# A change to a kernel

A Trainium2 kernel in raw Bass. Each change is traced through the code before it is run; then its result is given, and at the end why.

## The inputs

From the reference program:

~~~python
kernel_name = 'mk_metaformer_d4_conv_nhwc768_r4_90e6b5'
~~~

The reference program's inputs, by name, type and shape:

~~~text
x: float32 [1, 16, 16, 192]
L0_conv_wq: float32 [12, 16, 192]
L0_conv_bq: float32 [12, 16]
L0_conv_wk: float32 [12, 16, 192]
L0_conv_bk: float32 [12, 16]
L0_conv_wv: float32 [12, 16, 192]
L0_conv_bv: float32 [12, 16]
L0_conv_rel_pos_h: float32 [31, 16]
L0_conv_rel_pos_w: float32 [31, 16]
L0_conv_proj_w: float32 [192, 192]
L0_conv_proj_b: float32 [192]
L0_ffn_Wg: float32 [192, 8]
L0_ffn_W1: float32 [8, 192, 768]
L0_ffn_b1: float32 [8, 768]
L0_ffn_W2: float32 [8, 768, 192]
L0_ffn_b2: float32 [8, 192]
L1_conv_qkv_w: float32 [192, 576]
L1_conv_qkv_b: float32 [576]
L1_conv_proj_w: float32 [192, 192]
L1_conv_proj_b: float32 [192]
L1_conv_rel_pos_h: float32 [63, 16]
L1_conv_rel_pos_w: float32 [63, 16]
L1_ffn_Wr: float32 [192, 8]
L1_ffn_br: float32 [8]
L1_ffn_Wfc: float32 [8, 192, 768]
L1_ffn_bfc: float32 [8, 768]
L1_ffn_Wproj: float32 [8, 768, 192]
L1_ffn_bproj: float32 [8, 192]
L2_conv_qkv_w: float32 [192, 576]
L2_conv_qkv_b: float32 [576]
L2_conv_proj_w: float32 [192, 192]
L2_conv_proj_b: float32 [192]
L2_conv_rel_pos_h: float32 [63, 16]
L2_conv_rel_pos_w: float32 [63, 16]
L2_ffn_ln1_w: float32 [192]
L2_ffn_ln2_w: float32 [192]
L2_ffn_c_attn_w: float32 [576, 192]
L2_ffn_c_proj_w: float32 [192, 192]
L2_ffn_w_g: float32 [8, 192]
L2_ffn_c_fc: float32 [8, 192, 768]
L2_ffn_c_proj_e: float32 [8, 768, 192]
L3_conv_gate_w: float32 [8, 192]
L3_conv_w1: float32 [8, 768, 192]
L3_conv_b1: float32 [8, 768]
L3_conv_w2: float32 [8, 192, 768]
L3_conv_b2: float32 [8, 192]
L3_conv_ws1: float32 [768, 192]
L3_conv_bs1: float32 [768]
L3_conv_ws2: float32 [192, 768]
L3_conv_bs2: float32 [192]
L3_ffn_Wg_s: float32 [1, 192, 384]
L3_ffn_Wu_s: float32 [1, 192, 384]
L3_ffn_Wd_s: float32 [1, 384, 192]
L3_ffn_Wg_r: float32 [8, 192, 384]
L3_ffn_Wu_r: float32 [8, 192, 384]
L3_ffn_Wd_r: float32 [8, 384, 192]
L3_ffn_W_router: float32 [192, 8]
L3_ffn_expert_bias: float32 [8]
~~~

## The kernel

This version passes the check below. Parts that the changes do not touch are left out, as marked.

~~~python
from contextlib import ExitStack
import concourse.bass as bass
from concourse import mybir
F32 = mybir.dt.float32
F32R = mybir.dt.float32r
BF16 = mybir.dt.bfloat16
U32 = mybir.dt.uint32
ALU = mybir.AluOpType
ACT = mybir.ActivationFunctionType
AX = mybir.AxisListType
P = 128
SIDE = 16
T = SIDE * SIDE
TT = T // P
C = 192
KC = 2
CH = C // KC
CR = C - P
NH = 12
HD = C // NH
SLOT = 64
PAIRS = NH // 2
GROUPS = NH // 4
# ... lines 24 to 27 left out
E = 8
HB = 3
# ... lines 30 to 33 left out
CONST = {}
# ... lines 35 to 40 left out
ATTN = (dict(rel=True, eps=1e-6), dict(rel=True, eps=1e-6), dict(rel=True, eps=1e-6), dict(rel=False, eps=1e-5))
MOE = (
# ... lines 43 to 45 left out
    dict(n=9, act="gelu", b=True, rbias=False, over_all=False, cap=False, eps=1e-6),
# ... lines 47 to 53 stand in the diff
GROUP_KINDS = (("static",) * 2 + ("dynamic",) * 4, ("static",) * 2 + ("dynamic",) * 4, ("static",) * 4,
               ("shared",) * 2 + ("static",) * 2 + ("dynamic",) * 4, ("shared",) * 2 + ("static",) * 2 + ("dynamic",) * 4)
GROUP0 = [sum(len(kinds) for kinds in GROUP_KINDS[:m]) for m in range(6)]
SHARED = [kinds.count("shared") for kinds in GROUP_KINDS]
ROUTED = [len(kinds) - SHARED[m] for m, kinds in enumerate(GROUP_KINDS)]
ROUTED0 = [sum(ROUTED[:m]) for m in range(6)]
# ... lines 60 to 66 stand in the diff
CENTRED = (True, True, True, False, False)
FUNC = {"relu": ACT.Relu, "gelu_tanh": ACT.Gelu_apprx_tanh, "gelu": ACT.Gelu, "glu": ACT.Silu}
BLOCKS = (("attn", 0), ("moe", 0), ("attn", 1), ("moe", 1), ("attn", 2), ("attn", 3), ("moe", 2), ("moe", 3), ("moe", 4))
LN_WEIGHT = {("attn", 3): 0, ("moe", 2): 1}
LN_OF = {(kind, n): TT * (k + (2 if k >= BLOCKS.index(("attn", 3)) else 1)) for k, (kind, n) in enumerate(BLOCKS)}
def metaformer_kernel(nc, a, out):
    ctx = ExitStack()
    with ctx:
        def sb(name, shape, dt=F32):
            return ctx.enter_context(nc.sbuf_tensor(name, shape, dt))
        def sem(name):
            return ctx.enter_context(nc.semaphore(name))
        x = sb("x", [P, TT, C])
        tln = sb("tln", [P, TT, C])
        stats = {eps: sb(f"stats_{name}", [P, TT, 9]) for name, eps in (("a", 1e-6), ("b", 1e-5))}
# ... lines 82 to 95 stand in the diff
        qTs = stage1[0:CH, 0:512].rearrange("p (c t) -> p c t", c=KC)
        relall = stage1[:, 512:2000].rearrange("p (t r n) -> p t r n", t=TT, r=RELS)
# ... lines 98 to 116 stand in the diff
        v_st = sb("v_st", [P, TT, NH, 32])
# ... lines 118 to 122 left out
        xdT = qT[:, :, :].rearrange("p a t -> p (a t)").rearrange("p (c s) -> p c s", c=KC)
        comb = kT[:, :, :].rearrange("p a t -> p (a t)").rearrange("p (t s) -> p t s", t=TT)
        silu_g = q_st[:, 0].rearrange("p n s -> p (n s)")[:, 0:HB * P]
        disp = sb("disp", [P, TT, USED], F32R)
        xn_hi, xn_lo = sb("xn_hi", [P, TT, 2 * P], F32R), sb("xn_lo", [P, TT, 2 * P], F32R)
# ... lines 128 to 130 left out
        ylast = sb("ylast", [P, C])
# ... lines 132 to 138 stand in the diff
        many = sb("many", [E, E])
# ... lines 140 to 144 left out
        expl = sb("expl", [P, TT, E])
# ... lines 146 to 152 stand in the diff
        rden = sb("rden", [P, TT])
# ... lines 154 to 162 left out
        begun = sb("begun", [1, 16, E])
# ... lines 164 to 170 stand in the diff
        B_S, B_PT, B_O, B_PROJ = ((6, 7), (0, 1)), (2, 3), (4, 5, 4), (6, 7)
        B_LN, B_WARM, B_B1T = (7, 6), 0, 5
        B_HP, B_HT, B_TAIL, B_SUM = ((0, 1), (2, 3)), (5, 6), 7, 4
        B_XD, B_LAST, B_COUNT = (0, 1), (2, 3), 5
# ... lines 175 to 178 left out
        w1_in = [sem(f"expert_pair_w1_in{p}") for p in range(4)]
        w2_in = [sem(f"expert_pair_w2_in{p}") for p in range(4)]
        b1_in, b1_out, b1_row_in, lnm_in = sem("b1_in"), sem("b1_rows_out"), sem("b1_rows_in"), sem("lnm_in")
        sh_w1_in, sh_w2_in = sem("shared_w1_in"), sem("shared_w2_in")
# ... lines 183 to 188 left out
        var_ready, rstd_ready, xn_ready = sem("var_ready"), sem("rstd_ready"), sem("xn_ready")
# ... lines 190 to 196 left out
        v_psum, v_ready = sem("v_psum"), sem("v_ready")
# ... lines 198 to 203 left out
        o_psum, o_ready = sem("o_psum"), sem("o_ready")
# ... lines 205 to 210 stand in the diff
        blocks_ready, begun_psum, owner_ready = sem("overflow_blocks_ready"), sem("first_blocks_psum"), sem("block_owners_ready")
        ylast_clear, b2_in, tail_ready = sem("last_rows_cleared"), sem("b2_in"), sem("gate_columns_ready")
        xn_hi_ready, xn_lo_ready = sem("xn_high_ready"), sem("xn_low_ready")
# ... lines 214 to 216 left out
        xd_psum, xd_act, xd_dve = sem("static_tokens_psum"), sem("static_tokens_act"), sem("static_tokens_dve")
        xd2_psum, xd2_act, xd2_dve = sem("dynamic_tokens_psum"), sem("dynamic_tokens_act"), sem("dynamic_tokens_dve")
        w1c_act, w1c_pool, w1c_dve = sem("block_w1_copied_act"), sem("block_w1_copied_pool"), sem("block_w1_copied_dve")
        w2c_act, w2c_pool, w2c_dve = sem("block_w2_copied_act"), sem("block_w2_copied_pool"), sem("block_w2_copied_dve")
        hp_psum, hp_ready = sem("hidden_psum"), sem("hidden_ready")
# ... lines 222 to 226 left out
        def ln_bank(t, rows):
# ... lines 228 to 235 stand in the diff
            return bank[B_O[(g + 1) % 2]][:, T:2 * T]
        def head_rows(h):
            return slice(h * SLOT, (h + 1) * SLOT)
        def kT_copies(n, by_act):
# ... lines 240 to 251 stand in the diff
# ... lines 252 to 274 left out
        def _(sp):
            def load_w1(m, p):
# ... lines 277 to 284 left out
                else:
                    sp.dma_start(rw1[:, pair, 0:768], w[pair, :, 0:768].rearrange("e p n -> p e n")).then_inc(w1_in[p], 16)
                    if m == 4:
# ... lines 288 to 312 stand in the diff
                if i:
                    sp.dma_start(wqkv[0:CH, i % 2], a[f"A{i}_wqkv"]).then_inc(aw_in[i], 16)
# ... lines 315 to 342 left out
            for kind, n in BLOCKS:
                if kind == "attn":
# ... lines 345 to 362 left out
                    if n < 3:
                        for p in range(2 if n else 0, 4):
# ... lines 365 to 370 stand in the diff
# ... lines 371 to 373 left out
                elif n < 2:
# ... lines 375 to 377 left out
                    if n == 0:
# ... lines 379 to 382 left out
                        sp.dma_start(lnm[0:CR, 1:2], a["lnw"][P - CH:CH, 1, 1:2], allow_slow_non_contiguous=True).then_inc(lnm_in, 16)
                        sp.dma_start(lnm[CR:P, 1:2], a["lnw"][P - CH:CH, 1, 1:2], allow_slow_non_contiguous=True).then_inc(lnm_in, 16)
                    done = DYN0[n + 1]
# ... lines 386 to 394 stand in the diff
# ... lines 395 to 422 left out
        def _(pool):
            def ln(n):
                pool.wait_ge(var_ready, TT * (n + 1))
                pool.tensor_tensor(rstd[:, :], moments[:, :, 1], minus_half[:, :], ALU.pow).then_inc(rstd_ready, 1)
# ... lines 427 to 446 left out
            def attn(n):
                for t in range(TT if n == 0 else 0):
                    pool.wait_ge(rel_in[t], 16)
# ... lines 450 to 458 stand in the diff
# ... lines 459 to 466 left out
            def slot_tables():
# ... lines 468 to 472 left out
                pool.tensor_scalar(many[:, :], consts[0:E, CONST["iota"]], 32.0, None, ALU.mult).then_inc(tables_ready, 1)
                for k in range(4):
                    pool.wait_ge(tables_ready, tables + 1 + k)
# ... lines 476 to 492 stand in the diff
# ... lines 493 to 507 left out
                def w1_copy(d):
                    if d:
                        pool.wait_ge(hp_psum, 2 * (GROUP0[m] + SHARED[m] + STATIC_GROUPS + d))
# ... lines 511 to 517 stand in the diff
# ... lines 518 to 533 left out
# ... lines 534 to 539 stand in the diff
            for kind, n in BLOCKS:
# ... lines 541 to 553 left out
        def _(act):
            def x_transposed(k, weight):
                kind, n = BLOCKS[k]
                act.wait_ge(xT_psum, TT * k + 1)
# ... lines 558 to 565 stand in the diff
                    ins = act.activation(xT[0:rows, :, 0:P], ln_bank(0, rows), ACT.Copy)
                ins.then_inc(xT_act, 1)
            def attn(n):
# ... lines 569 to 612 left out
                def turned(p):
                    act.wait_ge(pT_psum, n * PAIRS + p + 1)
                    act.activation(pT[:, p % 3, 0].rearrange("p h t -> p (h t)"), bank[B_PT[0]][:, :], ACT.Copy).then_inc(pT_act, 1)
                exps(0)
                exps(1)
# ... lines 618 to 639 stand in the diff
                n1, n2 = w1_width(m), a[f"M{m}_w2"].shape[2]
# ... lines 641 to 662 stand in the diff
                                   scale=rstd[:, t:t + 1] if CENTRED[m] and not cfg["rbias"] else 1.0).then_inc(expl_ready, 1)
# ... lines 664 to 682 left out
                def w1_copy(d):
                    if d:
                        act.wait_ge(hp_psum, 2 * (GROUP0[m] + sh + STATIC_GROUPS + d))
# ... lines 686 to 692 stand in the diff
# ... lines 693 to 733 left out
            for k, (kind, n) in enumerate(BLOCKS):
# ... lines 735 to 737 left out
                else:
# ... lines 739 to 746 stand in the diff
                if k == 0:
                    pe.wait_ge(ident_in, 16)
# ... lines 749 to 758 stand in the diff
# ... lines 759 to 762 left out
            def attn(n, k):
# ... lines 764 to 912 left out
                def scales(g):
# ... lines 914 to 921 stand in the diff
                        ins = pe.matmul(scales_bank(g)[:, t * P:(t + 1) * P], rwide[:, (GROUPS * n + g) % 2, t, :], ident, start=True, stop=True)
# ... lines 923 to 933 stand in the diff
# ... lines 934 to 951 left out
            def moe(m, k):
# ... lines 953 to 962 left out
                def router():
                    pe.wait_ge(mw_in[m], {0: 16, 1: 48, 2: 48, 3: 16, 4: 48}[m])
                    for t in range(TT):
# ... lines 966 to 969 left out
                        for c in range(KC):
                            rows = (P, CR)[c]
                            ins = pe.matmul(tail[:, RT + t * E:RT + (t + 1) * E], xT[0:rows, c, t * P:(t + 1) * P],
# ... lines 973 to 980 stand in the diff
# ... lines 981 to 990 left out
                def static_tokens():
# ... lines 992 to 994 left out
                    for t in range(TT):
                        pe.wait_ge(disp_ready, TT * m + t + 1)
                        for c in range(KC):
# ... lines 998 to 1004 stand in the diff
                def dynamic_tokens():
                    pe.wait_ge(glu_ready if glu else hp_ready, sh + 1 if glu else 2 * (GROUP0[m] + sh) + 2)
                    for t in range(TT):
# ... lines 1008 to 1014 stand in the diff
                def used(r, n):
                    return n - 1 if r == ROUTED[m] - 1 and not cfg["cap"] else n
                def up(g):
                    at = GROUP0[m] + g
                    kind, n = GROUP_KINDS[m][g], tiles(m, g)
# ... lines 1020 to 1031 stand in the diff
                        d = DYN0[m] + r - STATIC_GROUPS
                        if r == STATIC_GROUPS:
                            pe.wait_ge(xd2_act, OPEN[m] + 1)
                            pe.wait_ge(xd2_dve, OPEN[m] + 1)
# ... lines 1036 to 1070 stand in the diff
                    at = GROUP0[m] + g
# ... lines 1072 to 1159 left out
                for r in range(ROUTED[m]):
# ... lines 1161 to 1164 left out
                        add(r - 1)
# ... lines 1166 to 1171 stand in the diff
                    nln += 1
# ... lines 1173 to 1176 left out
        def _(dve):
            own = [0]
            def then(ins):
                own[0] += 1
# ... lines 1181 to 1187 stand in the diff
                    then(dve.bn_stats(stats[eps][:, t, 0:6], src[:, t, :]))
# ... lines 1189 to 1197 stand in the diff
                        dve.tensor_scalar(dst[:, t, 0:C], src[:, t, :], moments[:, t, 0:1], None, ALU.subtract).then_inc(xn_ready, 1)
                    return
                dve.wait_ge(rstd_ready, n + 1)
                for t in range(TT):
                    dve.tensor_scalar(dst[:, t, 0:C], src[:, t, :], moments[:, t, 0:1], rstd[:, t:t + 1], ALU.subtract, ALU.mult)\
                        .then_inc(xn_ready, 1)
            def x_transposed(k, weight):
                kind, n = BLOCKS[k]
                dve.wait_ge(xT_psum, TT * (k + 1))
# ... lines 1207 to 1214 stand in the diff
                    ins = dve.tensor_copy(xT[0:rows, :, P:T], ln_bank(1, rows))
                ins.then_inc(xT_dve, 1)
            def attn(n):
# ... lines 1218 to 1326 left out
                def scaled(g):
                    dve.wait_ge(scale_ready, GROUPS * n + g + 1)
                    dve.wait_ge(o_psum, GROUPS * n + g + 1)
# ... lines 1330 to 1339 stand in the diff
# ... lines 1340 to 1362 left out
            def moe(m):
                cfg = MOE[m]
                glu, sh, w, cap = cfg["act"] == "glu", SHARED[m], width(m), cfg["cap"]
# ... lines 1366 to 1386 stand in the diff
                if cfg["rbias"]:
# ... lines 1388 to 1427 left out
                def gate():
# ... lines 1429 to 1442 left out
                    if not cap:
                        then(dve.scalar_tensor_tensor(g2[:, :], csum[:, :], 1.0, rden[:, :], ALU.subtract, ALU.mult))
                        then(dve.scalar_tensor_tensor(g21[:, :], csum[:, :], 2.0, rden[:, :], ALU.subtract, ALU.mult))
# ... lines 1446 to 1454 stand in the diff
                    dve.wait_ge(begun_psum, OPEN[m] + 1)
# ... lines 1456 to 1484 left out
                def w1_copy(d, i):
                    if d:
                        dve.wait_ge(hp_psum, 2 * (GROUP0[m] + sh + STATIC_GROUPS + d))
# ... lines 1488 to 1494 stand in the diff
# ... lines 1495 to 1503 left out
                def combine_turned(r):
                    for t in range(TT):
                        dve.wait_ge(combT_psum, TT * (ROUTED0[m] + r) + t + 1)
                        dve.tensor_copy(combT[:, r % 2, t * P:(t + 1) * P], bank[B_HT[t]][:, CT]).then_inc(combT_ready, 1)
# ... lines 1508 to 1529 left out
                else:
# ... lines 1531 to 1541 left out
# ... lines 1542 to 1552 stand in the diff
# ... lines 1553 to 1580 left out
                for t in range(TT):
# ... lines 1582 to 1585 left out
                    else:
                        then(ins)
# ... lines 1588 to 1594 stand in the diff
            dve.wait_ge(x_in, 16)
            nln, at = 0, None
            for k, (kind, n) in enumerate(BLOCKS):
                if (kind, n) == ("attn", 3):
                    ln(nln, x, 1e-5, tln, src_at=at)
                    nln += 1
                    dve.wait_ge(xn_ready, 2 * nln)
                    ln(nln, tln, 1e-5)
# ... lines 1603 to 1609 stand in the diff
                at = (attn if kind == "attn" else moe)(n)
# ... lines 1611 to 1697 left out
~~~

## The check

Each version is built for the chip and then run in the instruction-level simulator with its race detector on. The run must end, and the outputs must be finite and agree with the reference within bounds. A version can fail by a data race, a semaphore race, a deadlock, NaN or inf, wrong values, a read of memory that it has not written, or a refusal by the build. The simulator fills memory that was never written with NaN and refuses most reads of bytes that still belong to an earlier tile. The race detector takes semaphore waits and drains, with what follows from them, as order. Queue order serves between TensorE's matmuls and transposes, except in the row-tile case below; on another engine it does not order a compute instruction's write after an earlier compute instruction's read, whatever the distance. It also counts as data races, when nothing orders them, two engines on one PSUM bank and 32-partition quadrant, reads included; two matmuls from different row tiles of one tiling mode into one bank and quadrant; and two Pool instructions in which different Q7 cores both read or both write the same 16 partitions, the cores being counted from each operand's start partition. A wait on an engine's compute instruction covers its earlier compute instructions. Most reads of SBUF or PSUM bytes last written under another tensor's name are refused, padding included.

## Change 1, to the kernel above

~~~diff
--- before.py
+++ after.py
@@ -47,7 +47,6 @@
     dict(n=9, act="glu", b=False, rbias=True, over_all=False, cap=False, eps=1e-5),
 )
 CHUNKS = 2 * HB
-ROWS = (P, CR + 1)
 SLOTS = 3 * T
 EARLY = SLOTS - 2 * T
 USED = SLOTS - 32
@@ -60,7 +59,11 @@
 DYN0 = [sum(kinds.count("dynamic") for kinds in GROUP_KINDS[:m]) for m in range(6)]
 OPEN = (0, 1, None, 2, 3)
 BIAS = (0, 1, None, 2, None)
-W1_LOADS = (2, 4, 8, 10, 15)
+BIASED = (0, 1, 3)
+W1_LOADS = (3, 6, 10, 13, 18)
+BIAS_PARTS = 3
+W1_WIDTH = 768 + 384
+BIAS_AT = slice(W1_WIDTH, W1_WIDTH + 384 // 2)
 STATIC_GROUPS = 2
 SUMS_OF = 1 + TT
 WARM_LN, WARM_ROUTER = 3, 4
@@ -82,14 +85,15 @@
         moments = sb("moments", [P, TT, 2])
         minus_half = sb("minus_half", [P, TT])
         rstd = sb("rstd", [P, TT])
-        xn = sb("xn", [P, TT, C + 1])
+        xn = sb("xn", [P, TT, C])
+        scaled_xn = sb("scaled_xn", [P, TT, C])
         xT = sb("xT", [P, KC, T])
         consts = sb("consts", [P, CONST_W])
         ident = consts[:, CONST["ident"]]
         warm = sb("warm", [P, T])
-        rw1 = sb("rw1", [P, E, KC * 768])
+        rw1 = sb("rw1", [P, E, BIAS_AT.stop])
         rw2 = sb("rw2", [P, E, CHUNKS * C])
-        sw1 = sb("sw1", [P, 4, KC * 768])
+        sw1 = sb("sw1", [P, 4, BIAS_AT.stop])
         sw2 = sb("sw2", [P, 4, CHUNKS * C])
         stage1 = sw1[:, :, :].rearrange("p k n -> p (k n)")
         stage2 = sw2[:, :, :].rearrange("p k n -> p (k n)")
@@ -98,19 +102,21 @@
         rel = stage1[:, 2000:2768].rearrange("p (t a r n) -> p t a r n", t=TT, a=2, r=SIDE)
         rwide = stage1[:, 2768:3280].rearrange("p (g t r) -> p g t r", g=2, t=TT)
         probs = stage1[:, 3280:5328].rearrange("p (q h t k) -> p q h t k", q=2, h=2, t=TT)
-        oT = stage1[:, 5328:6096].rearrange("p (g t) -> p g t", g=GROUPS)
+        oT = stage1[:, 512:1280].rearrange("p (g t) -> p g t", g=GROUPS)
         pT = stage2[:, 0:3072].rearrange("p (q t h k) -> p q t h k", q=3, t=TT, h=2)
         rscale = stage2[:, 3072:3584].rearrange("p (g t) -> p g t", g=2)
         xb = stage2[:, 3584:3968].rearrange("p (t c) -> p t c", t=TT)
         bq4 = stage2[:, 3968:4160]
-        b1 = stage2[:, 4416:4416 + 3 * 9 * CHUNKS].rearrange("p (i n) -> p i n", i=3)
+        b1 = sb("b1", [P, 3, 9 * CHUNKS])
+        b1_rest = sb("b1_rest", [P, 3, 9 * CHUNKS])
+        b1_parts = sb("b1_parts", [P, BIAS_PARTS, 3, 9 * CHUNKS], BF16)
         wqkv = sb("wqkv", [P, 2, KC, 3 * C])
         wproj = sb("wproj", [P, 2, GROUPS, C])
         bqkv = sb("bqkv", [P, 3 * C])
         bproj = sb("bproj", [P, C])
         bq_col = sb("bq_col", [CH, 3, KC])
         reltab = sb("reltab", [CH, RELH])
-        shw1 = wqkv[:, :, :, :].rearrange("p i c n -> p (i c n)")[:, 0:KC * 768]
+        shw1 = wqkv[:, :, :, :].rearrange("p i c n -> p (i c n)")[:, 0:BIAS_AT.stop]
         shw2 = wproj[:, :, :, :].rearrange("p i g n -> p (i g n)")
         q_st = sb("q_st", [P, TT, NH, SLOT])
         k_st = sb("k_st", [P, TT, NH, SLOT])
@@ -132,7 +138,8 @@
         combT = sb("combT", [P, 2, T])
         wr = sb("wr", [P, 5, KC, E])
         rbias = sb("rbias", [P, 2, TT, E])
-        b1T = sb("b1T", [9 * CHUNKS, 3, P])
+        b1T = sb("b1T", [9 * CHUNKS, BIAS_PARTS, P], BF16)
+        one_rows = sb("one_rows", [P, P], BF16)
         lnw = sb("lnw", [CH, 2, KC])
         lnm = sb("lnm", [P, KC])
         later = sb("later", [P, SLOTS - EARLY])
@@ -146,7 +153,7 @@
         hits = sb("hits", [P, TT, 2, E])
         first = hits[:, :, 0]
         sel = sb("sel", [P, TT, E], BF16)
-        counting = sb("counting", [P, 2, P], BF16)
+        counting = sb("counting", [P, 3, P], BF16)
         chosen = sb("chosen", [P, TT, E])
         den = sb("den", [P, TT])
         csum = sb("csum", [P, TT])
@@ -164,7 +171,7 @@
         owner = sb("owner", [1, 16], U32)
         gates = sb("gates", [P, TT, E + 1])
         scratch = nc.dram_tensor("rel_scratch", [3, T, RELW], F32, kind="Internal").ap()
-        b1_rows = nc.dram_tensor("b1_rows", [3, 9 * CHUNKS, P], F32, kind="Internal").ap()
+        b1_rows = nc.dram_tensor("b1_rows", [3, BIAS_PARTS, 9 * CHUNKS, P], BF16, kind="Internal").ap()
         bank = [ctx.enter_context(nc.psum_tensor(f"bank{i}", [P, 512], F32)) for i in range(8)]
         B_QT0, B_QK, B_REL, B_V = (0, 2), (1, 2), (3, 4, 5, 6), (7, 5, 5, 5)
         B_KT, B_QT_FIRST, B_QT_SECOND, B_QT_REST = (0, 1, 2), 3, (0, 1), 4
@@ -205,6 +212,8 @@
         proj_psum = sem("proj_psum")
         tables_ready, pad_ready, thirds_ready = sem("slot_tables_ready"), sem("weight_rows_cleared"), sem("lnm_cleared")
         b1T_psum, b1T_ready = sem("b1T_psum"), sem("b1T_ready")
+        b1_clear = sem("b1_unused_columns_cleared")
+        b1_split, one_rows_ready, scaled_ready = sem("b1_parts_ready"), sem("one_rows_ready"), sem("scaled_tokens_ready")
         r_psum, negm_ready, expl_ready = sem("router_psum"), sem("neg_logit_max_ready"), sem("exp_logits_ready")
         sel_ready, pos_psum, gates_ready = sem("selection_ready"), sem("positions_psum"), sem("gates_ready")
         counting_ready, count_psum = sem("counting_tables_ready"), sem("counts_psum")
@@ -228,8 +237,9 @@
             return bank[B_LN[t]][0:rows, 0:KC * P].rearrange("p (k n) -> p k n", k=KC)
         def keys_of(n, t):
             return (t + 1) * P if n == 3 else T
-        def b1_row(m, e, e_end):
-            return b1_rows[BIAS[m]:BIAS[m] + 1, e * CHUNKS:e_end * CHUNKS, :].rearrange("a (e c) n -> a e (c n)", c=CHUNKS)
+        def b1_row(m, b, e, e_end):
+            rows = b1_rows[BIAS[m], :, e * CHUNKS:e_end * CHUNKS, :]
+            return rows.rearrange("p (e b c) n -> p b e (c n)", b=2, c=HB)[:, b]
         def scores_bank(p, h):
             return bank[B_S[p % 2][h]][:, :].rearrange("p (t k) -> p t k", t=TT)
         def scales_bank(g):
@@ -240,12 +250,8 @@
             return 3 + (2 if by_act else 1) * n
         def width(m):
             return CAP if MOE[m]["cap"] else 32
-        def split_rows(m):
-            return not MOE[m]["b"]
-        def rows_of(m, c):
-            return P if c == 0 or split_rows(m) else CR + 1
         def w1_width(m):
-            return 768 + 384 if split_rows(m) else 2 * 768
+            return BIAS_AT.stop if MOE[m]["b"] else W1_WIDTH
         def tiles(m, g):
             kind = GROUP_KINDS[m][g]
             return 1 if kind == "shared" else P // width(m)
@@ -288,25 +294,37 @@
                         for e in range(2 * p, 2 * p + 2):
                             load_halves(rw1[:, e, 768:1152], w[e], w1_in[p])
                     else:
-                        sp.dma_start(rw1[0:CR, pair, 768:2 * 768], w[pair, 0:CR, 768:2 * 768].rearrange("e p n -> p e n")).then_inc(w1_in[p], 16)
+                        for b in range(2):
+                            at = 768 + b * 384
+                            sp.dma_start(rw1[b * CR:(b + 1) * CR, pair, 768:1152], w[pair, 0:CR, at:at + 384].rearrange("e p n -> p e n"))\
+                                .then_inc(w1_in[p], 16)
             def load_halves(to, w, landed):
                 for b in range(2):
-                    half = w[0:CR, 768:2 * 768].rearrange("p (h u n) -> p u h n", h=HB, u=2)[:, b]
-                    sp.dma_start(to[b * CR:(b + 1) * CR].rearrange("p (h n) -> p h n", h=HB), half).then_inc(landed, 16)
+                    sp.dma_start(to[b * CR:(b + 1) * CR].rearrange("p (h n) -> p h n", h=HB), interleaved(w, b)).then_inc(landed, 16)
+            def interleaved(w, b):
+                return w[0:CR, 768:2 * 768].rearrange("p (h u n) -> p u h n", h=HB, u=2)[:, b]
             def load_w2(m, p):
                 pair, n2 = slice(2 * p, 2 * p + 2), a[f"M{m}_w2"].shape[2]
                 sp.dma_start(rw2[:, pair, 0:n2], a[f"M{m}_w2"][pair].rearrange("e p n -> p e n")).then_inc(w2_in[p], 16)
             def load_b1_rows(m):
-                sp.dma_start(rw1[CR:CR + 1, :, 768:2 * 768], b1_row(m, 0, E)).then_inc(b1_row_in, 16)
+                sp.wait_ge(b1_out, 16 * (BIAS[m] + 1))
+                for b in range(2):
+                    sp.dma_start(rw1[b * CR:b * CR + BIAS_PARTS, :, BIAS_AT].bitcast(BF16), b1_row(m, b, 0, E)).then_inc(b1_row_in, 16)
             def load_shared(m):
                 w = a[f"M{m}_w1"]
                 sp.dma_start(shw1[:, 0:768], w[E:E + 1, :, 0:768].rearrange("a p n -> (a p) n")).then_inc(sh_w1_in, 16)
-                if split_rows(m):
-                    load_halves(shw1[:, 768:1152], w[E], sh_w1_in)
-                else:
-                    sp.dma_start(shw1[0:CR, 768:2 * 768], w[E:E + 1, 0:CR, 768:2 * 768].rearrange("a p n -> (a p) n")).then_inc(sh_w1_in, 16)
                 if MOE[m]["b"]:
-                    sp.dma_start(shw1[CR:CR + 1, 768:2 * 768], b1_row(m, E, E + 1).rearrange("a e n -> a (e n)")).then_inc(sh_w1_in, 16)
+                    sp.wait_ge(b1_out, 16 * (BIAS[m] + 1))
+                for b in range(2):
+                    rows = slice(b * CR, (b + 1) * CR)
+                    if MOE[m]["act"] == "glu":
+                        to, half = shw1[rows, 768:1152].rearrange("p (h n) -> p h n", h=HB), interleaved(w[E], b)
+                    else:
+                        to, half = shw1[rows, 768:1152], w[E, 0:CR, 768 + b * 384:768 + (b + 1) * 384]
+                    sp.dma_start(to, half).then_inc(sh_w1_in, 16)
+                    if MOE[m]["b"]:
+                        sp.dma_start(shw1[b * CR:b * CR + BIAS_PARTS, BIAS_AT].bitcast(BF16), b1_row(m, b, E, E + 1).rearrange("p e n -> p (e n)"))\
+                            .then_inc(sh_w1_in, 16)
                 n2 = a[f"M{m}_w2"].shape[2]
                 sp.dma_start(shw2[:, 0:n2], a[f"M{m}_w2"][E:E + 1].rearrange("a p n -> (a p) n")).then_inc(sh_w2_in, 16)
             def load_attn(i):
@@ -365,6 +383,8 @@
                             load_w1(n, p)
                         for p in range(4):
                             load_w2(n, p)
+                    if n == 1:
+                        load_b1_rows(1)
                     if n == 2:
                         for m in (3, 4):
                             load_small(m)
@@ -386,9 +406,6 @@
                     sp.wait_ge(w1c_act, done)
                     sp.wait_ge(w1c_pool, done)
                     sp.wait_ge(w1c_dve, 2 * done - n - 1)
-                    if n == 0:
-                        sp.wait_ge(b1_out, 32)
-                        load_b1_rows(1)
                     for p in range(2):
                         load_w1(n + 1, p)
                     sp.wait_ge(w2c_act, done)
@@ -450,9 +467,16 @@
                     pool.tensor_copy(q_st[:, t, :, HD:HD + SIDE], rel[:, t, 0].rearrange("p r n -> p n r")).then_inc(q_rel_pool, 1)
                 if n == 0:
                     pool.wait_ge(q_rel_pool, TT)
-                    for e in range(E):
-                        pool.memset(rw1[CR:P, e, 768:2 * 768], 0.0).then_inc(pad_ready, 1)
-                        pool.wait_ge(pad_ready, e + 1)
+                    pool.memset(rw1[:, :, BIAS_AT], 0.0).then_inc(pad_ready, 1)
+                    pool.wait_ge(b1_clear, 1)
+                    pool.wait_ge(b1_in, 48)
+                    pool.tensor_copy(b1_parts[:, 0], b1[:, :, :]).then_inc(b1_split, 1)
+                    pool.wait_ge(b1_split, 1)
+                    pool.tensor_tensor(b1_rest[:, :, :], b1[:, :, :], b1_parts[:, 0], ALU.subtract).then_inc(b1_split, 1)
+                    pool.wait_ge(b1_split, 2)
+                    pool.tensor_copy(b1_parts[:, 1], b1_rest[:, :, :]).then_inc(b1_split, 1)
+                    pool.wait_ge(b1_split, 3)
+                    pool.tensor_tensor(b1_parts[:, 2], b1_rest[:, :, :], b1_parts[:, 1], ALU.subtract).then_inc(b1_split, 1)
                 if not ATTN[n]["rel"]:
                     pool.wait_ge(qT_psum, 4 * n)
                     pool.memset(q_st[:, :, :, HD:HD + 2 * SIDE], 0.0).then_inc(q_clear, 1)
@@ -476,17 +500,21 @@
                     pool.tensor_scalar(block_id[:, 4 * k:4 * k + 4], consts[0:1, CONST["iota"]][:, 0:4], 4.0, float(k), ALU.mult, ALU.add)\
                         .then_inc(tables_ready, 1)
             def low_halves(m):
+                tokens = xn
+                if CENTRED[m]:
+                    tokens = scaled_xn
+                    pool.wait_ge(xn_ready, LN_OF[("moe", m)])
+                    pool.wait_ge(rstd_ready, LN_OF[("moe", m)] // TT)
+                    for t in range(TT):
+                        pool.tensor_scalar(tokens[:, t, :], xn[:, t, :], rstd[:, t:t + 1], None, ALU.mult).then_inc(scaled_ready, 1)
+                    pool.wait_ge(scaled_ready, TT * (m + 1))
                 pool.wait_ge(xn_hi_ready, m + 1)
-                ends = ((0, C + 1),)
-                if split_rows(m):
-                    ends = ((0, C), (C, 2 * P))
-                for first, end in ends:
+                for first, end in ((0, C), (C, 2 * P)):
                     at = min(first, P)
-                    ins = pool.tensor_tensor(xn_lo[:, :, first:end], xn[:, :, at:at + end - first], xn_hi[:, :, first:end].bitcast(F32), ALU.subtract)
+                    ins = pool.tensor_tensor(xn_lo[:, :, first:end], tokens[:, :, at:at + end - first], xn_hi[:, :, first:end].bitcast(F32), ALU.subtract)
                 ins.then_inc(xn_lo_ready, 1)
             def moe(m):
-                if not CENTRED[m]:
-                    low_halves(m)
+                low_halves(m)
                 pool.wait_ge(gates_ready, m + 1)
                 places = width(m) * E
                 for t in range(TT):
@@ -511,7 +539,8 @@
                     else:
                         for p in range(4):
                             pool.wait_ge(w1_in[p], 16 * W1_LOADS[m])
-                        pool.wait_ge(b1_row_in, 16 * (OPEN[m] + 1 if MOE[m]["b"] else 3))
+                        if MOE[m]["b"]:
+                            pool.wait_ge(b1_row_in, 32 * (OPEN[m] + 1))
                     pool.tensor_copy(sw1[:, 1, 0:n1], rw1[:, bass.ds(ids[d], 1), 0:n1].rearrange("p a n -> p (a n)")).then_inc(w1c_pool, 1)
                 def w2_copy(d):
                     if d:
@@ -534,6 +563,7 @@
                 w2_copy(3)
             pool.tensor_copy(counting[:, 0], consts[:, CONST["earlier"]]).then_inc(counting_ready, 1)
             pool.tensor_copy(counting[:, 1], consts[:, CONST["ones"]]).then_inc(counting_ready, 1)
+            pool.tensor_copy(counting[:, 2], ident).then_inc(counting_ready, 1)
             slot_tables()
             pool.wait_ge(tables_ready, 13)
             nln = 1
@@ -558,8 +588,8 @@
                 if weight is not None:
                     act.wait_ge(lnm_in, 80)
                     for c in range(KC):
-                        rows = rows_of(n, c) if kind == "moe" else CH
-                        by = lnm[0:rows, c:c + 1] if kind == "moe" else lnw[:, weight, c:c + 1]
+                        rows = P if kind == "moe" else CH
+                        by = lnm[:, c:c + 1] if kind == "moe" else lnw[:, weight, c:c + 1]
                         ins = act.activation(xT[0:rows, c, 0:P], ln_bank(0, rows)[:, c], ACT.Copy, scale=by)
                 else:
                     rows = P if kind == "moe" else CH
@@ -618,22 +648,27 @@
                 last_queries()
                 turned(0)
                 exps(2)
+                if n < 3:
+                    rows = MOE[BIASED[n]]["n"] * CHUNKS
+                    act.wait_ge(b1T_ready, n + 1)
+                    act.dma_start(b1_rows[n, :, 0:rows, :].rearrange("p r n -> r p n"), b1T[0:rows]).then_inc(b1_out, 16)
                 turned(1)
                 exps(3)
                 scales(0)
                 turned(2)
                 exps(4)
                 turned(3)
+                if n == 0:
+                    act.wait_ge(pad_ready, 1)
+                    act.wait_ge(b1_out, 16)
+                    for b in range(2):
+                        act.dma_start(rw1[b * CR:b * CR + BIAS_PARTS, :, BIAS_AT].bitcast(BF16), b1_row(0, b, 0, E)).then_inc(b1_row_in, 16)
                 exps(5, 0)
                 turned(4)
                 exps(5, 1)
                 scales(1)
                 turned(5)
                 scales(2)
-                if n == 0:
-                    act.wait_ge(b1T_ready, 2)
-                    act.dma_start(b1_rows[:, 0:E * CHUNKS].rearrange("i r n -> r i n"), b1T[0:E * CHUNKS]).then_inc(b1_out, 16)
-                    act.dma_start(b1_rows[2, E * CHUNKS:], b1T[E * CHUNKS:, 2]).then_inc(b1_out, 16)
             def moe(m):
                 cfg = MOE[m]
                 glu, sh = cfg["act"] == "glu", SHARED[m]
@@ -641,22 +676,14 @@
                 act.wait_ge(xn_ready, LN_OF[("moe", m)])
                 if CENTRED[m]:
                     act.wait_ge(rstd_ready, LN_OF[("moe", m)] // TT)
-                    if m == 0:
-                        act.activation(xn_hi[:, :, C:C + 1], xn[:, :, C:], ACT.Copy)
-                    for t in range(TT):
-                        ins = act.activation(xn_hi[:, t, 0:C], xn[:, t, 0:C], ACT.Copy, scale=rstd[:, t:t + 1])
-                        if split_rows(m):
-                            ins = act.activation(xn_hi[:, t, C:], xn[:, t, P:C], ACT.Copy, scale=rstd[:, t:t + 1])
+                    for t in range(TT):
+                        by = rstd[:, t:t + 1]
+                        act.activation(xn_hi[:, t, 0:C], xn[:, t, :], ACT.Copy, scale=by)
+                        ins = act.activation(xn_hi[:, t, C:], xn[:, t, P:C], ACT.Copy, scale=by)
                     ins.then_inc(xn_hi_ready, 1)
-                elif split_rows(m):
-                    act.activation(xn_hi[:, :, 0:C], xn[:, :, 0:C], ACT.Copy)
+                else:
+                    act.activation(xn_hi[:, :, 0:C], xn[:, :, :], ACT.Copy)
                     act.activation(xn_hi[:, :, C:], xn[:, :, P:C], ACT.Copy).then_inc(xn_hi_ready, 1)
-                else:
-                    act.activation(xn_hi[:, :, 0:C + 1], xn[:, :, :], ACT.Copy).then_inc(xn_hi_ready, 1)
-                if m == 0:
-                    act.wait_ge(b1_out, 32)
-                    act.wait_ge(pad_ready, E)
-                    act.dma_start(rw1[CR:CR + 1, :, 768:2 * 768], b1_row(0, 0, E)).then_inc(b1_row_in, 16)
                 act.wait_ge(negm_ready, m + 1)
                 for t in range(TT):
                     act.activation(expl[:, t, :], logits[:, t, :], ACT.Exp, bias=nmax_l[:, t:t + 1],
@@ -686,7 +713,8 @@
                     else:
                         for p in range(4):
                             act.wait_ge(w1_in[p], 16 * W1_LOADS[m])
-                        act.wait_ge(b1_row_in, 16 * (OPEN[m] + 1 if cfg["b"] else 3))
+                        if cfg["b"]:
+                            act.wait_ge(b1_row_in, 32 * (OPEN[m] + 1))
                     act.activation(sw1[:, 0, 0:n1], rw1[:, bass.ds(ids[d], 1), 0:n1].rearrange("p a n -> p (a n)"), ACT.Copy).then_inc(w1c_act, 1)
                 def w2_copy(d):
                     if d:
@@ -739,8 +767,8 @@
                     moe(n)
         @block.tensor
         def _(pe):
-            def columns(of, m, t, c):
-                return of[:, t, c * P:c * P + rows_of(m, c)]
+            def columns(of, t, c):
+                return of[:, t, c * P:(c + 1) * P]
             def x_transposed(k, n):
                 moe_next = BLOCKS[k][0] == "moe"
                 stay_warm(13 if BLOCKS[k] == ("attn", 3) else 5 if not moe_next or BLOCKS[k][1] > 2 else WARM_LN)
@@ -749,10 +777,9 @@
                 for t in range(TT):
                     pe.wait_ge(xn_ready, 2 * n + t + 1)
                     for c in range(KC):
-                        at, rows = (c * P, (P, CR + 1)[c]) if moe_next else (c * CH, CH)
-                        if BLOCKS[k] == ("moe", 4) and c:
+                        at, rows = (c * P, (P, CR)[c]) if moe_next else (c * CH, CH)
+                        if moe_next and SHARED[BLOCKS[k][1]] and c:
                             pe.matmul(bank[B_LN[t]][CR:P, P:2 * P], xn[:, t, P:C], ident, start=True, stop=True)
-                            rows = CR
                         ins = pe.transpose(bank[B_LN[t]][0:rows, c * P:(c + 1) * P], xn[:, t, at:at + rows], ident)
                     ins.then_inc(xT_psum, 1)
                 if not moe_next:
@@ -914,8 +941,8 @@
                     if g == 0:
                         pe.wait_ge(v_ready, n + 1)
                     pe.wait_ge(rwide_ready, 4 * (GROUPS * n + g + 1))
-                    if n == 0 and g == 0:
-                        pe.wait_ge(b1T_ready, 2)
+                    if n < 3 and g == 0:
+                        pe.wait_ge(b1T_ready, n + 1)
                     if g:
                         pe.wait_ge(o_ready, GROUPS * n + g)
                     for t in range(TT):
@@ -923,11 +950,13 @@
                     ins.then_inc(scale_psum, 1)
                 pe.wait_ge(kT_act, kT_copies(n, True))
                 pe.wait_ge(kT_dve, kT_copies(n, False))
-                if n == 0:
-                    pe.wait_ge(b1_in, 48)
-                    for i in range(3):
-                        rows = MOE[(0, 1, 3)[i]]["n"] * CHUNKS
-                        ins = pe.transpose(bank[B_B1T][0:rows, i * P:(i + 1) * P], b1[:, i, 0:rows], ident)
+                if n < 3:
+                    rows = MOE[BIASED[n]]["n"] * CHUNKS
+                    pe.wait_ge(counting_ready, 3)
+                    pe.wait_ge(b1_split, 4)
+                    pe.wait_ge(v_ready, n + 1)
+                    for part in range(BIAS_PARTS):
+                        ins = pe.matmul(bank[B_B1T][0:rows, part * P:(part + 1) * P], b1_parts[:, part, n, 0:rows], counting[:, 2], start=True, stop=True)
                     ins.then_inc(b1T_psum, 1)
                 stay_warm(3, B_PT[0])
                 probs_transposed(0)
@@ -973,8 +1002,6 @@
                                             wr[0:rows, m, c, :], start=(c == 0), stop=(c == KC - 1))
                     ins.then_inc(r_psum, 1)
                 def positions():
-                    if m == 0:
-                        pe.wait_ge(counting_ready, 2)
                     pe.wait_ge(sel_ready, m + 1)
                     earlier, ones = counting[:, 0], counting[:, 1]
                     pe.matmul(tail[:, RT + 16:RT + 16 + E], earlier, sel[:, 0, :], start=True, stop=True)
@@ -998,7 +1025,7 @@
                             for q, part in enumerate((xn_hi, xn_lo)):
                                 if t == 0 and c == 0 and q == 1:
                                     pe.wait_ge(xn_lo_ready, m + 1)
-                                ins = pe.matmul(bank[B_XD[c]][0:rows_of(m, c), 0:slots], columns(part, m, t, c), disp[:, t, 0:slots],
+                                ins = pe.matmul(bank[B_XD[c]][:, 0:slots], columns(part, t, c), disp[:, t, 0:slots],
                                                 start=(t == 0 and q == 0), stop=(t == TT - 1 and q == 1))
                             if t == TT - 1:
                                 ins.then_inc(xd_psum, 1)
@@ -1008,7 +1035,7 @@
                         pe.wait_ge(disp2_ready, TT * OPEN[m] + t + 1)
                         for c in range(KC):
                             for q, part in enumerate((xn_hi, xn_lo)):
-                                ins = pe.matmul(bank[B_XD[c]][0:rows_of(m, c), 0:USED - EARLY], columns(part, m, t, c), disp[:, t, EARLY:],
+                                ins = pe.matmul(bank[B_XD[c]][:, 0:USED - EARLY], columns(part, t, c), disp[:, t, EARLY:],
                                                 start=(t == 0 and q == 0), stop=(t == TT - 1 and q == 1))
                             if t == TT - 1:
                                 ins.then_inc(xd2_psum, 1)
@@ -1020,12 +1047,12 @@
                     r = g - sh
                     if kind == "shared":
                         if g == 0:
-                            pe.wait_ge(sh_w1_in, {3: 48, 4: 96}[m])
+                            pe.wait_ge(sh_w1_in, {3: 80, 4: 128}[m])
                     elif kind == "static":
                         if r == 0:
                             pe.wait_ge(xd_act, m + 1)
-                            if not cfg["cap"]:
-                                pe.wait_ge(b1_row_in, 16 * (OPEN[m] + 1 if cfg["b"] else 3))
+                            if cfg["b"]:
+                                pe.wait_ge(b1_row_in, 32 * (OPEN[m] + 1))
                         for p in range(r * n // 2, (r + 1) * n // 2):
                             pe.wait_ge(w1_in[p], 16 * W1_LOADS[m])
                     else:
@@ -1036,35 +1063,32 @@
                         pe.wait_ge(w1c_act, d + 1)
                         pe.wait_ge(w1c_pool, d + 1)
                         pe.wait_ge(w1c_dve, 2 * (d + 1) - OPEN[m] - (r == ROUTED[m] - 1))
-                    def piece(b, c, i):
-                        rows = slice(b * CR, (b + 1) * CR) if c and split_rows(m) else slice(0, rows_of(m, c))
-                        if kind == "shared":
-                            weights, tokens = shw1, xT[rows, c, g * P:(g + 1) * P]
-                        else:
-                            weights = rw1[:, r * n + i] if kind == "static" else sw1[:, i]
-                            tokens = xdT[rows, c, r * P + i * w:r * P + (i + 1) * w]
-                        to = bank[B_HP[at % 2][b]][i * P // n:(i + 1) * P // n, 0:384]
-                        if c and split_rows(m):
-                            weights = weights[rows, 768:1152]
-                        elif glu:
-                            weights = weights[rows, 0:768].rearrange("p (h u n) -> p u h n", h=HB, u=2)[:, b]
-                            to = to.rearrange("p (h n) -> p h n", h=HB)
-                        else:
-                            weights = weights[rows, c * 768 + b * 384:c * 768 + (b + 1) * 384]
-                        return pe.matmul(to, tokens, weights, start=(c == 0), stop=(c == KC - 1))
+                    def half_of(b, i):
+                        return bank[B_HP[at % 2][b]][i * P // n:(i + 1) * P // n, 0:384]
+                    def weights_of(i):
+                        return shw1 if kind == "shared" else rw1[:, r * n + i] if kind == "static" else sw1[:, i]
+                    def tokens_of(rows, c, i):
+                        return xT[rows, c, g * P:(g + 1) * P] if kind == "shared" else xdT[rows, c, r * P + i * w:r * P + (i + 1) * w]
                     for b in range(2):
                         for i in range(used(r, n)):
-                            ins = piece(b, 0, i)
+                            to, weights = half_of(b, i), weights_of(i)[:, b * 384:(b + 1) * 384]
+                            if glu:
+                                to = to.rearrange("p (h n) -> p h n", h=HB)
+                                weights = weights_of(i)[:, 0:768].rearrange("p (h u n) -> p u h n", h=HB, u=2)[:, b]
+                            pe.matmul(to, tokens_of(slice(0, P), 0, i), weights, start=True, stop=False)
                         if b == 0 and kind == "static" and r == 0:
                             pe.wait_ge(xd_dve, m + 1)
-                        if not split_rows(m):
-                            for i in range(used(r, n)):
-                                ins = piece(b, 1, i)
-                            ins.then_inc(hp_psum, 1)
-                    if split_rows(m):
+                    for i in range(used(r, n)):
+                        for b in range(2):
+                            rows = slice(b * CR, (b + 1) * CR)
+                            ins = pe.matmul(half_of(b, i), tokens_of(rows, 1, i), weights_of(i)[rows, 768:W1_WIDTH], start=False, stop=not cfg["b"])
+                            if i == used(r, n) - 1 and not cfg["b"]:
+                                ins.then_inc(hp_psum, 1)
+                    if cfg["b"]:
                         for i in range(used(r, n)):
                             for b in range(2):
-                                ins = piece(b, 1, i)
+                                rows = slice(b * CR, b * CR + (BIAS_PARTS if kind == "shared" else CR))
+                                ins = pe.matmul(half_of(b, i), one_rows[rows, 0:P // n], weights_of(i)[rows, BIAS_AT].bitcast(BF16), start=False, stop=True)
                                 if i == used(r, n) - 1:
                                     ins.then_inc(hp_psum, 1)
                 def turn(g):
@@ -1166,6 +1190,7 @@
                     down(sh + r)
                 add(ROUTED[m] - 1)
             pe.wait_ge(warm_ready, 1)
+            pe.wait_ge(one_rows_ready, 2)
             nln = 0
             for k, (kind, n) in enumerate(BLOCKS):
                 if (kind, n) == ("attn", 3):
@@ -1181,7 +1206,7 @@
                 ins.then_inc(dve_own, 1)
             def settle():
                 dve.wait_ge(dve_own, own[0])
-            def ln(n, src, eps, dst=xn, src_at=None, first=0, ones_column=None, centred=False):
+            def ln(n, src, eps, dst=xn, src_at=None, first=0, centred=False):
                 for t in range(first, TT):
                     if src_at is not None:
                         dve.wait_ge(dve_own, src_at[t])
@@ -1189,9 +1214,6 @@
                 settle()
                 for t in range(TT):
                     dve.bn_aggr(moments[:, t, :], stats[eps][:, t, :]).then_inc(var_ready, 1)
-                if ones_column is not None:
-                    then(dve.memset(xn[:, :, C:], ones_column))
-                    settle()
                 if centred:
                     dve.wait_ge(var_ready, TT * (n + 1))
                     for t in range(TT):
@@ -1207,8 +1229,8 @@
                 if weight is not None:
                     dve.wait_ge(lnm_in, 80)
                     for c in range(KC):
-                        rows = rows_of(n, c) if kind == "moe" else CH
-                        by = lnm[0:rows, c:c + 1] if kind == "moe" else lnw[:, weight, c:c + 1]
+                        rows = P if kind == "moe" else CH
+                        by = lnm[:, c:c + 1] if kind == "moe" else lnw[:, weight, c:c + 1]
                         ins = dve.tensor_scalar(xT[0:rows, c, P:T], ln_bank(1, rows)[:, c], by, None, ALU.mult)
                 else:
                     rows = P if kind == "moe" else CH
@@ -1330,10 +1352,12 @@
                     dve.tensor_tensor(oT[:, g, :], bank[B_O[g]][:, 0:T], rscale[:, (GROUPS * n + g) % 2, :], ALU.mult).then_inc(o_ready, 1)
                 row_max(0)
                 row_max(1)
-                if n == 0:
-                    dve.wait_ge(b1T_psum, 1)
-                    dve.tensor_copy(b1T[0:E * CHUNKS, 0:2].rearrange("p i n -> p (i n)"), bank[B_B1T][0:E * CHUNKS, 0:2 * P]).then_inc(b1T_ready, 1)
-                    dve.tensor_copy(b1T[:, 2], bank[B_B1T][0:9 * CHUNKS, 2 * P:3 * P]).then_inc(b1T_ready, 1)
+                if n < 3:
+                    rows = MOE[BIASED[n]]["n"] * CHUNKS
+                    dve.wait_ge(b1T_psum, n + 1)
+                    if n:
+                        dve.wait_ge(b1_out, 16 * n)
+                    dve.tensor_copy(b1T[0:rows].rearrange("p i n -> p (i n)"), bank[B_B1T][0:rows, 0:BIAS_PARTS * P]).then_inc(b1T_ready, 1)
                 recip(0)
                 turned(0)
                 recip(1)
@@ -1366,21 +1390,8 @@
                 n1, n2 = w1_width(m), a[f"M{m}_w2"].shape[2]
                 iota = consts[:, CONST["iota"]]
                 tail = bank[B_TAIL]
-                def low_halves():
+                if CENTRED[m]:
                     dve.wait_ge(rstd_ready, LN_OF[("moe", m)] // TT)
-                    dve.wait_ge(xn_hi_ready, m + 1)
-                    if m == 0:
-                        then(dve.tensor_tensor(xn_lo[:, :, C:C + 1], xn[:, :, C:], xn_hi[:, :, C:C + 1].bitcast(F32), ALU.subtract))
-                    for t in range(TT):
-                        for first_column, end in ((0, C), (C, 2 * P)) if split_rows(m) else ((0, C),):
-                            at = min(first_column, P)
-                            ins = dve.scalar_tensor_tensor(xn_lo[:, t, first_column:end], xn[:, t, at:at + end - first_column], rstd[:, t:t + 1],
-                                                           xn_hi[:, t, first_column:end].bitcast(F32), ALU.mult, ALU.subtract)
-                            if t < TT - 1 or end < (2 * P if split_rows(m) else C):
-                                then(ins)
-                    ins.then_inc(xn_lo_ready, 1)
-                if CENTRED[m]:
-                    low_halves()
                 dve.wait_ge(r_psum, m + 1)
                 lp = tail[:, RT:RT + TT * E].rearrange("p (t e) -> p t e", t=TT)
                 scores = lp
@@ -1446,9 +1457,9 @@
                 def static_tokens():
                     dve.wait_ge(xd_psum, 2 * m + 2)
                     slots = 2 * T if cap else T
-                    to, of = xdT[0:rows_of(m, 1), 1, 0:slots], bank[B_XD[1]][0:rows_of(m, 1), 0:slots]
+                    to, of = xdT[:, 1, 0:slots], bank[B_XD[1]][:, 0:slots]
                     if cap:
-                        dve.tensor_scalar(to, of, lnm[0:rows_of(m, 1), 1:2], None, ALU.mult).then_inc(xd_dve, 1)
+                        dve.tensor_scalar(to, of, lnm[:, 1:2], None, ALU.mult).then_inc(xd_dve, 1)
                     else:
                         dve.tensor_copy(to, of).then_inc(xd_dve, 1)
                 def dynamic_dispatch():
@@ -1488,7 +1499,8 @@
                     else:
                         for p in range(4):
                             dve.wait_ge(w1_in[p], 16 * W1_LOADS[m])
-                        dve.wait_ge(b1_row_in, 16 * (OPEN[m] + 1 if cfg["b"] else 3))
+                        if cfg["b"]:
+                            dve.wait_ge(b1_row_in, 32 * (OPEN[m] + 1))
                     dve.tensor_copy(sw1[:, 2 + i, 0:n1], rw1[:, bass.ds(ids[4 * i + d], 1), 0:n1].rearrange("p a n -> p (a n)")).then_inc(w1c_dve, 1)
                 def w2_copy(d, i):
                     if d:
@@ -1542,11 +1554,11 @@
                     ids = (*ids2, *ids3)
                     if glu:
                         glu_hidden(sh)
+                    combine_turned(0)
                     w1_copy(0, 0)
-                    combine_turned(0)
                     w1_copy(0, 1)
                     dve.wait_ge(xd2_psum, 2 * OPEN[m] + 2)
-                    dve.tensor_copy(xdT[0:rows_of(m, 1), 1, EARLY:USED], bank[B_XD[1]][0:rows_of(m, 1), 0:USED - EARLY]).then_inc(xd2_dve, 1)
+                    dve.tensor_copy(xdT[:, 1, EARLY:USED], bank[B_XD[1]][:, 0:USED - EARLY]).then_inc(xd2_dve, 1)
                     turned(0)
                     if glu:
                         glu_hidden(sh + 1)
@@ -1588,7 +1600,11 @@
                 at = [own[0] - 1, own[0]]
                 return at
             dve.memset(warm[:, :], 1.0).then_inc(warm_ready, 1)
-            then(dve.memset(xn[:, :, C:], 1.0))
+            then(dve.memset(one_rows[:, :], 0.0))
+            settle()
+            for b in range(2):
+                dve.memset(one_rows[b * CR:b * CR + BIAS_PARTS, :], 1.0).then_inc(one_rows_ready, 1)
+            dve.memset(b1[:, 0:2, E * CHUNKS:], 0.0).then_inc(b1_clear, 1)
             for eps, part in stats.items():
                 then(dve.memset(part[:, :, 6:8], 0.0))
                 then(dve.memset(part[:, :, 8:9], C * eps))
@@ -1603,7 +1619,7 @@
                 elif (kind, n) == ("moe", 2):
                     ln(nln, tln, 1e-5, src_at=at, centred=CENTRED[n])
                 else:
-                    ln(nln, x, (ATTN if kind == "attn" else MOE)[n]["eps"], src_at=at, ones_column=0.0 if (kind, n) == ("moe", 4) else None,
+                    ln(nln, x, (ATTN if kind == "attn" else MOE)[n]["eps"], src_at=at,
                        centred=kind == "moe" and CENTRED[n])
                 nln += 1
                 x_transposed(k, LN_WEIGHT.get((kind, n)))
~~~

### Trace

1. Hunks in order.
   - Constants: `ROWS` goes; `BIASED`, `W1_LOADS` (3,6,10,13,18), `BIAS_AT` 1152:1344 arrive.
   - Buffers: `xn` narrows; `scaled_xn`, `b1_rest`, `b1_parts`, `one_rows` are new; `b1` becomes its own tensor; `rw1`, `sw1` shrink; `oT` moves to stage1 512:1280; `b1T`, `counting`, `b1_rows` change.
   - Semaphores: `b1_clear`, `b1_split`, `one_rows_ready`, `scaled_ready`.
   - SP: half loads, bias loads, shared loads, and `load_b1_rows(1)` moved to attn 1.
   - Pool: clears bias columns, splits b1, takes all of `low_halves`, third counting table.
   - ACT: one bias store per attention, new bias load, xn_hi always 256 wide.
   - PE: transposes for moe 3, bias matmuls in bank 5 per attention, `up` rewritten, row counts.
   - DVE: ones column removed, b1T copy per attention, `combine_turned(0)` earlier, new memsets.

2. Space. Bytes per partition: rw1 8·192·4 = 6144 less, sw1 3072 less, b1T 768 less, xn 8 less. Added: scaled_xn 1536, b1 and b1_rest 648 each, b1_parts 972, one_rows 256, counting 256. The net is 5676 bytes smaller. Four more semaphores are named.

3. Load counts. For m=0 each pair gets one load of 0:768 plus two halves: 3. m=1 gives 6. m=2 adds 4, as the old table (4 to 8) did. m=3 adds 3, giving 13; m=4 adds 1+4, giving 18. Shared m=3: 1 + 2 halves + 2 bias = 5, or 80; m=4 adds 3, or 128. All match the waits.

4. Layout of c=1. Both row halves hold columns 768:1152, with b=0 in rows 0:64 and b=1 in rows 64:128. `tokens_of(rows, 1, i)` needs the tokens twice. xn_hi columns 128:192 and 192:256 both come from xn 128:192, and `columns(part, t, 1)` takes 128:256, so xdT has both. For shared groups xT rows 64:128 come from the matmul into `bank[B_LN[t]][CR:P, P:2 * P]`, now done for moe 3 and 4. For moe 0 to 2 those bank rows are older data from bank 7 or 6, which attention scores or earlier products wrote; the router reads only CR rows. That closes.

5. Bias values. `b1_parts[:, 0]` is b1 in bf16, the rest is b1 minus it, then the second part, then the third. Pool waits 1, 2, 3 between the dependent instructions. Does Pool read unwritten b1? i=0,1 columns 48:54 are cleared by DVE (`b1_clear`), the remainder lands by `b1_in` 48. The identity matmul against `counting[:, 2]` is exact for bf16, giving [rows,128] at columns part·128, up to 384 in bank 5. All parts are bf16 on both operands.

6. Bias path through DRAM. ACT stores `b1T[0:rows]` to `b1_rows[n]`; n=0,1,2 equals BIAS of m=0,1,3. `b1_row` splits 6 chunks per expert as b=2, c=3, so half b is 384 contiguous values, matching 192 fp32 words in BIAS_AT. b1T is rewritten in attention n only after `b1_out` 16·n. SP waits 32 for m=1 and 48 for m=3. Could the third store's increment meet SP's wait for 32? Moe 1 needs `b1_row_in` 64, which follows that wait, so attention 2 comes later.

7. Zero rows. `pool.memset(rw1[:, :, BIAS_AT], 0.0)` precedes ACT's bias DMA by `pad_ready` 1. PE waits `b1_row_in` 32, which carries both. Copies to sw1 take 1344 columns on all partitions, so the 64-row bias matmul reads zeros beyond row 3. Is the fp32 copy of bf16 pairs safe? A finite bf16 in the upper half makes a finite fp32 pattern; a zero upper half with a nonzero lower half is subnormal, and copies of those are a small risk at bias tails only. The shared group reads just 3 rows, which the DMA wrote, at 0 and 64.

8. Reuse of bias bytes. `load_b1_rows(1)` left the moe 0 branch for attention 1. SP has already waited `w1c_act`, `w1c_pool` and `w1c_dve` for moe 0; a copy with d≥1 waited hp_psum past the static groups, so static and dynamic readers are done. The call for m=3 is in left-out lines; moe 2 does not read BIAS_AT.

9. `up`. hp_psum counts two per group: without bias, both b at the last i of c=1; with bias, both b at the last i of the bias loop. Row tile b always writes bank `B_HP[..][b]`, so rows 0:64 and 64:128 never meet in a bank. The c=0 matmul has start=True in its own quadrants before the others. The Trainium skill's PSUM page says start clears the bank by quadrant, and the later pieces have start=False, so sums hold. `xd_dve` is waited before c=1.

10. Bank 5 in attentions 1 and 2. V lies in bank 5 there; PE waits `v_ready` n+1 before the bias matmuls. scales(0) writes bank 5 columns 256:512, and it now waits `b1T_ready` n+1. Could PE's earlier `v_ready` wait deadlock with DVE's `dve.wait_ge(b1T_psum, n + 1)`? Only if the V copy stands after DVE's b1T wait or behind ACT's turned(0). For n=0 V is in bank 7, which scores reuse, so it is copied early; the V copy for n≥1 is left out. Relative-position readers of bank 5 precede scores, since scores need them. No printed line shows a cycle.

11. ACT in attention. It waits `b1T_ready` after turned(0) and exps(2); DVE's copy stands before recip(0) and needs only PE and an earlier store. In attention 0, ACT waits `pad_ready`, set by Pool before the split that PE needs. No cycle.

12. `oT` at 512:1280 overlaps relall. relall is drained to DRAM and read back before rel reaches q_st, then scores, then `o_psum`, before DVE writes oT. The next relall or sw1[:,0] write comes after the projection changed x (tln in attention 3) and xn_ready rose. The end of probs, 5328, is within 4·1344 = 5376.

13. Pool `low_halves`. It waits xn_ready, rstd_ready, then `scaled_ready` TT·(m+1), with m=0,1,2 centred in sequence. Rewriting scaled_xn or xn_lo follows hp_psum waits, which PE reached after `xn_lo_ready`. Slices 192:256 against tokens 128:192 agree in shape.

14. DVE order. `combine_turned(0)` already stood before the second dynamic copy, which PE's dynamic group needs; PE must issue it without either copy. `counting_ready` was removed from positions, but PE waited 3 in attention 0. one_rows: clear, settle, two memsets at partitions 0 and 64, and PE waits 2.

15. No printed step fails. The riskiest new access is the bank 5 bias transpose in attentions 1 and 2, closed by `pe.wait_ge(v_ready, n + 1)` and `pe.wait_ge(b1T_ready, n + 1)`; what remains is the unseen place of the V copy. The forecast is a pass.

Verdict before the run: it passes the check (chance of passing: 77 in 100).

### Result

The version passed the check. It also gave the right result on a Trainium2 chip.

## Why change 1 passed

A near version deadlocked:

~~~text
DeadlockException: Deadlock detected!
simulate(): machine quiescent with 45 timeline(s) still parked — deadlock:
  core 0 I-114: parked on SemWait { wait: SyncWait { sync_type: semaphore, id: 122, ant_name: Some("b1_rows_out"), wait_mode: sem_ge_imm, wait_value: Some(32), wait_reg: None }, receive_overhead_ns: 0 }
  core 0 I-1228: parked on SemWait { wait: SyncWait { sync_type: semaphore, id: 162, ant_name: Some("qT_psum"), wait_mode: sem_ge_imm, wait_value: Some(5), wait_reg: None }, receive_overhead_ns: 8 }
[cut]
~~~

From that version to this one:

~~~diff
--- before.py
+++ after.py
@@ -314,4 +314,6 @@
                 w = a[f"M{m}_w1"]
                 sp.dma_start(shw1[:, 0:768], w[E:E + 1, :, 0:768].rearrange("a p n -> (a p) n")).then_inc(sh_w1_in, 16)
+                if MOE[m]["b"]:
+                    sp.wait_ge(b1_out, 16 * (BIAS[m] + 1))
                 for b in range(2):
                     rows = slice(b * CR, (b + 1) * CR)
@@ -382,4 +384,6 @@
                         for p in range(4):
                             load_w2(n, p)
+                    if n == 1:
+                        load_b1_rows(1)
                     if n == 2:
                         for m in (3, 4):
@@ -403,6 +407,4 @@
                     sp.wait_ge(w1c_pool, done)
                     sp.wait_ge(w1c_dve, 2 * done - n - 1)
-                    if n == 0:
-                        load_b1_rows(1)
                     for p in range(2):
                         load_w1(n + 1, p)
@@ -953,4 +955,5 @@
                     pe.wait_ge(counting_ready, 3)
                     pe.wait_ge(b1_split, 4)
+                    pe.wait_ge(v_ready, n + 1)
                     for part in range(BIAS_PARTS):
                         ins = pe.matmul(bank[B_B1T][0:rows, part * P:(part + 1) * P], b1_parts[:, part, n, 0:rows], counting[:, 2], start=True, stop=True)
~~~

SP issues its DMAs and waits in program order, so a wait in SP for something a later attention produces is the easiest thing to break here. `b1_out` rises by 16 per attention, after exps(2): `act.dma_start(b1_rows[n, ...` for n = 0, 1, 2. `load_b1_rows(1)` opens with `sp.wait_ge(b1_out, 16 * (BIAS[m] + 1))`, that is 32, so it needs attention 1's store.

In this version the call stands in SP's attention branch, `if n == 1: load_b1_rows(1)`. SP reaches it after its earlier work for attention 1.

The near version called it in the `n == 0` part of SP's moe branch, before `load_w1(n + 1, p)` and everything SP's attention branch issues for attention 1. The message shows both ends: I-114 parked on `b1_rows_out` at 32, and I-1228 parked on `qT_psum` at 5, the first value past attention 0's four. Attention 1 therefore had not reached its first count on `qT_psum`, and its store could not come. Which later SP load PE lacked is not named.

The rule comes from the code and the message: a wait must not precede, on its own queue, a DMA that its producer needs. The near diff also adds `pe.wait_ge(v_ready, n + 1)`, which orders bank 5, and a `b1_out` wait in `load_shared`; that message tests neither.

The trace in hindsight. The real risk was closed only in part. Step 6 placed the wait for 32 before moe 1, and step 11 cleared ACT of a cycle, but step 8 treated the moved `load_b1_rows(1)` only as a question of byte reuse; SP's own order against attention 1's store was never traced. Step 15 ranked bank 5 as riskiest, another line that the near diff adds.

Recounted: 9992 bytes saved less 4316 added gives 5676; W1 loads 3, 6, 10, 13, 18; shared waits 80 and 128.

Step 10 rested on the left-out V copy and step 8 partly on the left-out call for m = 3. The pass settles that neither deadlocks. The chip's right result shows that step 7's fp32 copies of bf16 pairs did no visible harm with these inputs.

To carry over. When a DMA load gains or moves with a wait on a store made in a later phase, list what the same queue still has to issue for that phase, and check that the wait stands after all of it.
